# Attention phase: the staging buffers for the probability halves, the semaphores of their transposing DMAs, and the waits on both

A Trainium2 kernel in raw Bass, reviewed for correctness before it was run.

## The reference

~~~python
import numpy as np
import jax
import jax.numpy as jnp
def _softmax(x, axis=-1):
    return jax.nn.softmax(x, axis=axis)
def _gelu(x):
    return jax.nn.gelu(x, approximate=True)
def _silu(x):
    return jax.nn.silu(x)
def _sigmoid(x):
    return jax.nn.sigmoid(x)
def _layernorm(x, axis=-1, eps=1e-05):
    m = jnp.mean(x, axis=axis, keepdims=True)
    v = jnp.var(x, axis=axis, keepdims=True)
    return (x - m) / jnp.sqrt(v + eps)
def _scatter_add(tgt, idx, src, axis=0):
    return tgt.at[idx].add(src)
def _segment_sum(src, seg, n):
    return jax.ops.segment_sum(src, seg, n)
kernel_name = 'mk_seq_preln_d1_jaxref_r8_e99c20'
def setup_inputs(seed: int=0):
    np.random.seed(seed)
    _w = jnp.asarray
    def _L0_attn_setup():
        import jax, jax.numpy as jnp
        import numpy as np
        B, S, H = (1, 256, 512)
        NH = 32
        Q_LORA, KV_LORA = (192, 64)
        QK_NOPE, QK_ROPE = (128, 64)
        Q_HEAD = QK_NOPE + QK_ROPE
        V_HEAD = 128
        key = jax.random.key(seed)
        ks = jax.random.split(key, 12)
        def lin(k, out_d, in_d):
            s = 1.0 / np.sqrt(in_d)
            return jax.random.uniform(k, (out_d, in_d), jnp.float32, -s, s)
        return {'hidden_size': jax.random.normal(ks[0], (B, S, H), jnp.float32), 'Wq_c': lin(ks[1], Q_LORA, H), 'bq_c': jnp.zeros((Q_LORA,), jnp.float32), 'Wq_up': lin(ks[2], NH * Q_HEAD, Q_LORA), 'bq_up': jnp.zeros((NH * Q_HEAD,), jnp.float32), 'Wkv_c': lin(ks[3], KV_LORA + QK_ROPE, H), 'bkv_c': jnp.zeros((KV_LORA + QK_ROPE,), jnp.float32), 'Wkv_up': lin(ks[4], NH * (QK_NOPE + V_HEAD), KV_LORA), 'bkv_up': jnp.zeros((NH * (QK_NOPE + V_HEAD),), jnp.float32), 'Wo': lin(ks[5], H, V_HEAD), 'bo': jnp.zeros((H,), jnp.float32)}
    _L0_attn_in = _L0_attn_setup()
    def _L0_ffn_setup():
        import jax, jax.numpy as jnp
        import numpy as np
        import math
        D = 512
        TOKENS = (4, 256)
        P = 0.8
        def conn_dense(kernel, x):
            w = jnp.where(kernel, jnp.asarray(1.0, x.dtype), jnp.asarray(-1.0, x.dtype))
            return x @ w
        def ei_dense(x, kernel, scale, p):
            in_dim = x.shape[-1]
            ne = round(in_dim * p)
            x_exc = x[..., :ne]
            x_inh = x[..., ne:]
            xx = jnp.concatenate([x_exc, -p / (1.0 - p) * x_inh], axis=-1)
            return scale * conn_dense(kernel, xx)
        key = jax.random.key(seed)
        ks = jax.random.split(key, 4)
        x = jax.random.normal(ks[0], (*TOKENS, D), dtype=jnp.float32)
        k0 = jax.random.bernoulli(ks[1], 0.5, (D, D))
        k1 = jax.random.bernoulli(ks[2], 0.5, (D, D))
        k2 = jax.random.bernoulli(ks[3], 0.5, (D, D))
        s = jnp.asarray(1.0 / math.sqrt(D), dtype=jnp.float32)
        return {'x': x, 'k0': k0, 's0': s, 'k1': k1, 's1': s, 'k2': k2, 's2': s}
    _L0_ffn_in = _L0_ffn_setup()
    _d = {'L0_attn_hidden_size': _L0_attn_in['hidden_size'], 'L0_attn_Wq_c': _L0_attn_in['Wq_c'], 'L0_attn_bq_c': _L0_attn_in['bq_c'], 'L0_attn_Wq_up': _L0_attn_in['Wq_up'], 'L0_attn_bq_up': _L0_attn_in['bq_up'], 'L0_attn_Wkv_c': _L0_attn_in['Wkv_c'], 'L0_attn_bkv_c': _L0_attn_in['bkv_c'], 'L0_attn_Wkv_up': _L0_attn_in['Wkv_up'], 'L0_attn_bkv_up': _L0_attn_in['bkv_up'], 'L0_attn_Wo': _L0_attn_in['Wo'], 'L0_attn_bo': _L0_attn_in['bo'], 'L0_ffn_k0': _L0_ffn_in['k0'], 'L0_ffn_s0': _L0_ffn_in['s0'], 'L0_ffn_k1': _L0_ffn_in['k1'], 'L0_ffn_s1': _L0_ffn_in['s1'], 'L0_ffn_k2': _L0_ffn_in['k2'], 'L0_ffn_s2': _L0_ffn_in['s2']}
    _x0 = _d['L0_attn_hidden_size']
    _d['L0_attn_hidden_size'] = jax.random.normal(jax.random.fold_in(jax.random.key(seed), 1), (2, 1024, 512), dtype=_x0.dtype)
    del _x0
    return _d
def reference(L0_attn_hidden_size, L0_attn_Wq_c, L0_attn_bq_c, L0_attn_Wq_up, L0_attn_bq_up, L0_attn_Wkv_c, L0_attn_bkv_c, L0_attn_Wkv_up, L0_attn_bkv_up, L0_attn_Wo, L0_attn_bo, L0_ffn_k0, L0_ffn_s0, L0_ffn_k1, L0_ffn_s1, L0_ffn_k2, L0_ffn_s2):
    def _L0_attn_ref(hidden_size, Wq_c, bq_c, Wq_up, bq_up, Wkv_c, bkv_c, Wkv_up, bkv_up, Wo, bo):
        import jax, jax.numpy as jnp
        import numpy as np
        B, S, H = (1, 256, 512)
        NH = 32
        Q_LORA, KV_LORA = (192, 64)
        QK_NOPE, QK_ROPE = (128, 64)
        Q_HEAD = QK_NOPE + QK_ROPE
        V_HEAD = 128
        b, s, _ = hidden_size.shape
        q_c = hidden_size @ Wq_c.T + bq_c
        q = (q_c @ Wq_up.T + bq_up).reshape(b, s, NH, Q_HEAD).transpose(0, 2, 1, 3)
        kv = hidden_size @ Wkv_c.T + bkv_c
        kv_nope, kv_rope = (kv[..., :KV_LORA], kv[..., KV_LORA:])
        kvu = (kv_nope @ Wkv_up.T + bkv_up).reshape(b, s, NH, QK_NOPE + V_HEAD).transpose(0, 2, 1, 3)
        k_nope, v = (kvu[..., :QK_NOPE], kvu[..., QK_NOPE:])
        k_rope = jnp.broadcast_to(kv_rope[:, None, :, :], (b, NH, s, QK_ROPE))
        k = jnp.concatenate([k_nope, k_rope], axis=-1)
        scores = jnp.einsum('bhqd,bhkd->bhqk', q, k) / np.sqrt(Q_HEAD)
        attn = jax.nn.softmax(scores, axis=-1)
        o = jnp.einsum('bhqk,bhkv->bhqv', attn, v)
        out = jnp.einsum('bhsv,Hv->bsH', o, Wo) + bo
        return out
    def _L0_ffn_ref(x, k0, s0, k1, s1, k2, s2):
        import jax, jax.numpy as jnp
        import numpy as np
        import math
        D = 512
        TOKENS = (4, 256)
        P = 0.8
        def conn_dense(kernel, x):
            w = jnp.where(kernel, jnp.asarray(1.0, x.dtype), jnp.asarray(-1.0, x.dtype))
            return x @ w
        def ei_dense(x, kernel, scale, p):
            in_dim = x.shape[-1]
            ne = round(in_dim * p)
            x_exc = x[..., :ne]
            x_inh = x[..., ne:]
            xx = jnp.concatenate([x_exc, -p / (1.0 - p) * x_inh], axis=-1)
            return scale * conn_dense(kernel, xx)
        h = s0 * conn_dense(k0, x)
        h = jax.nn.relu(h) * 2.0
        h = ei_dense(h, k1, s1, P)
        h = jax.nn.relu(h) * 2.0
        return ei_dense(h, k2, s2, P)
    x = L0_attn_hidden_size
    x = x + _L0_attn_ref(_layernorm(x, axis=-1), L0_attn_Wq_c, L0_attn_bq_c, L0_attn_Wq_up, L0_attn_bq_up, L0_attn_Wkv_c, L0_attn_bkv_c, L0_attn_Wkv_up, L0_attn_bkv_up, L0_attn_Wo, L0_attn_bo)
    x = x + _L0_ffn_ref(_layernorm(x, axis=-1), L0_ffn_k0, L0_ffn_s0, L0_ffn_k1, L0_ffn_s1, L0_ffn_k2, L0_ffn_s2)
    return x
_drawn_inputs = setup_inputs
def setup_inputs(seed=0):
    import zlib
    import numpy as np
    out = dict(_drawn_inputs(seed))
    spreads = {'L0_attn_bq_c': (0.0, 0.8),
     'L0_attn_bq_up': (0.0, 0.8),
     'L0_attn_bkv_c': (0.0, 0.1),
     'L0_attn_bkv_up': (0.0, 0.1),
     'L0_attn_bo': (0.0, 0.1)}
    factors = {'L0_attn_Wq_c': 3.935, 'L0_attn_Wq_up': 3.698}
    for name, (base, spread) in spreads.items():
        noise = np.random.default_rng([zlib.crc32(name.encode()), seed]).standard_normal(out[name].shape)
        drawn = base * np.exp(spread * noise) if base else spread * noise
        out[name] = jnp.asarray(drawn.astype(out[name].dtype))
    for name, factor in factors.items():
        out[name] = (out[name] * factor).astype(out[name].dtype)
    return out
~~~

## The kernel before

This version passed the check below.

Parts that the change does not touch are left out, as marked.

~~~python
from contextlib import ExitStack
from functools import partial
import numpy as np
import concourse.bass as bass
from concourse import mybir
F32 = mybir.dt.float32
F32R = mybir.dt.float32r
F16 = mybir.dt.float16
U8 = mybir.dt.uint8
I32 = mybir.dt.int32
ACT = mybir.ActivationFunctionType
ALU = mybir.AluOpType
AX = mybir.AxisListType
ds = bass.ds
P = 128
NH = 32
NOPE, ROPE, VH = 128, 64, 128
QHEAD = NOPE + ROPE
QL, KVL = 192, 64
QB = QL - P
HID = 512
KT = HID // P
BATCH, SEQ = 2, 1024
TOK = BATCH * SEQ
TT = TOK // P
BLK = 512
NB = TOK // BLK
UN = BLK // P
KEYT = SEQ // P
NG = NB * NH
EPS = 1e-5
SCALE = float(1.0 / np.sqrt(QHEAD))
EXC = round(HID * 0.8)
INH = float(np.float32(-0.8 / (1.0 - 0.8)))
R_WK = QL
R_BK = R_WK + KVL
R_BQ = R_BK + 1
R_QR = R_BQ + 1
R_N = R_QR + 2 * ROPE
HG = 4
LIFT = float(12 * np.log(2.0))
NORM_MAX = 23.0
TINY = 1e-30
def f32(ap):
    return ap.bitcast(F32)
def prepare(nc, dram, keep):
    with ExitStack() as ctx:
        sb = lambda n, s, d=F32: ctx.enter_context(nc.sbuf_tensor(n, s, d))
        ps = lambda n: ctx.enter_context(nc.psum_tensor(n, [P, 512], F32))
        sem = lambda n: ctx.enter_context(nc.semaphore(n))
# ... lines 51 to 94 left out
        W = 66
        B0 = UN * KVL
        REACH, TERM, TOP = 3, 6, 7
# ... lines 98 to 100 left out
        block = ctx.enter_context(nc.Block())
        def turns(eng, head, turn):
            head(0)
            with eng.Fori(0, NB - 1) as n:
# ... lines 105 to 107 left out
        def _(pool):
# ... lines 109 to 121 left out
            for j in range(3):
                c = slice(j * P, (j + 1) * P)
                nc.gpsimd.tensor_tensor(wlL[:, :, c], wl[:, :, c], f32(wlH[:, :, c]), ALU.subtract).then_inc(wlL_ready, 1)
            def scale_rope(n, i):
                pool.wait_ge(raw_in[i], 16 * n + 16)
# ... lines 127 to 129 left out
            def low_latents(n, which):
                tok = ds(n * BLK, BLK)
                for j in which:
# ... lines 133 to 135 left out
                    nc.gpsimd.tensor_tensor(keep[part + "L"][0:rows, tok], src[0:rows, :], high if j == 0 else f32(high),
                                            ALU.subtract).then_inc(latent_low, 1)
            nc.gpsimd.memset(wsum[:], 0.0).then_inc(wsum_clear, 1)
            nc.gpsimd.memset(f32(split[1][:, :, 0, :]), 0.0).then_inc(wsum_clear, 1)
# ... lines 140 to 185 left out
        def _(pe):
            mm = nc.tensor.matmul
            def turned(n, tiles):
                for t in tiles:
                    pe.wait_ge(xnL_ready, UN * n + t + 1)
# ... lines 191 to 225 left out
            def turn(n, nxt):
# ... lines 227 to 238 left out
                else:
                    project(n, range(3))
                    turned(nxt, (0, 1))
                    absorb(n, 0)
                pe.wait_ge(n_out, n + 1)
                pe.wait_ge(proj_out, 3 * n + 2)
                if nxt is not None:
                    turned(nxt, (2, 3))
                turn_back(n)
                if nxt is not None:
                    absorb(n, 1)
            turns(pe, head, turn)
            pe.wait_ge(wc_ready, 1)
            pe.wait_ge(q_step, 1)
            mm(psA[0:NH, 0:1], bqk[:], ones[:], start=True, stop=True).then_inc(bsum_done, 1)
            banks = (psT[0], psT[1], psE, psF)
            for n in range(NB):
                tok, out = slice(n * BLK, (n + 1) * BLK), banks[n][0:NH, :]
                pe.wait_ge(latent_low, 3 * n + 4)
                mm(out, wcAH[:], keep["qaH"][:, tok], start=True, stop=False)
                mm(out, wcAH[:], keep["qaL"][:, tok], start=False, stop=False)
                mm(out, wcAL[:], keep["qaH"][:, tok], start=False, stop=False)
                mm(out, wcBHL[:], keep["qbH"][:, tok], start=False, stop=False)
                mm(out, wcBHL[:], keep["qbL"][:, tok], start=False, stop=True).then_inc(cT_done, 1)
                if n == 1:
                    pe.wait_ge(q_step, REACH)
                    pe.wait_ge(n_out, NB + 1)
                    mm(psN[:, B0 + 1:B0 + 2], ones_all[:], reach[:, 0:1], start=True, stop=True).then_inc(reach_done, 1)
                if n == 2:
                    pe.wait_ge(q_step, TERM)
                    pe.wait_ge(proj_out, 3 * NB)
                    mm(psB[0:1, 0:P], term[:], ident[:], start=True, stop=True).then_inc(term_turned, 1)
            pe.wait_ge(q_step, TOP)
            mm(psN[:, B0 + 2:B0 + 3], ones_all[0:1, :], top[0:1, :], start=True, stop=True).then_inc(top_spread, 1)
            for n in range(NB):
                pe.wait_ge(cT_out, n + 1)
# ... lines 275 to 278 left out
        def _(act):
# ... lines 280 to 282 left out
            def read_turned(n, tiles):
                for t in tiles:
                    act.wait_ge(xn_used, UN * n + t + 2)
                    nc.scalar.activation(xnH[:, :, t * P:(t + 1) * P], psT[t % 2][:].rearrange("p (k c) -> p k c", k=KT),
                                         ACT.Copy).then_inc(xnH_ready, 1)
            def read_absorbed(n, i):
                g = 2 * n + i
                act.wait_ge(absorbed, g + 1)
                act.wait_ge(split_done, g + 1)
                heads = ds(g * HG, HG)
                nc.scalar.activation(full[:, :, 0, 0:KVL], vA[:, :, 0:KVL], ACT.Copy, scale=SCALE)
                nc.scalar.activation(full[0:QB, :, 1, 0:KVL], vB[0:QB, :, 0:KVL], ACT.Copy, scale=SCALE)
                nc.scalar.activation(wcA[:, heads], vA[:, :, KVL], ACT.Copy, scale=SCALE)
                nc.scalar.activation(wcB[0:QB, heads], vB[0:QB, :, KVL], ACT.Copy, scale=SCALE)
                nc.scalar.activation(keep["beff"][0:KVL, heads], vB[QB:P, :, KVL + 1], ACT.Copy,
                                     scale=SCALE).then_inc(emptied, 1)
            def head(n):
# ... lines 300 to 302 left out
                act.wait_ge(w_in, 32)
                nc.scalar.activation(wlH[:], wl[:], ACT.Copy).then_inc(wlH_ready, 1)
                nc.scalar.activation(wabs[:, :, 0:P], wl[:, :, 0:P], ACT.Abs).then_inc(wabs_ready, 1)
                nc.scalar.activation(pbabs[:], pb[:], ACT.Abs).then_inc(wabs_ready, 1)
# ... lines 307 to 326 left out
            def turn(n, nxt):
# ... lines 328 to 339 left out
                else:
# ... lines 341 to 347 left out
                    squares(2 * n + 1, 1)
            turns(act, head, turn)
            act.wait_ge(bsum_done, 1)
            nc.scalar.activation(bsum[0:NH, :], psA[0:NH, 0:1], ACT.Copy).then_inc(bsum_out, 1)
            act.wait_ge(bsum_out, 1)
            act.wait_ge(q_step, 2)
# ... lines 354 to 359 left out
        def _(dve):
            v = nc.vector
            def norm(n):
# ... lines 363 to 377 left out
                for t in range(UN):
                    v.tensor_scalar(xn[:, t, :], rows(t), mv[:, t, 0:1], rstd[:, t:t + 1],
                                    ALU.subtract, ALU.mult).then_inc(xn_ready, 1)
            def low_turned(n, tiles):
                for t in tiles:
                    dve.wait_ge(xnH_ready, UN * n + t + 1)
                    at = (slice(None), slice(None), slice(t * P, (t + 1) * P))
                    v.tensor_tensor(xnL[at], psT[t % 2][:].rearrange("p (k c) -> p k c", k=KT), f32(xnH[at]),
                                    ALU.subtract).then_inc(xnL_ready, 1)
            def split_absorbed(n, i):
                g = 2 * n + i
# ... lines 389 to 399 left out
                dve.wait_ge(half_done, 2 * g + 1)
                v.tensor_tensor(low, full[:, :, 0, :], f32(high), ALU.subtract)
                dve.wait_ge(half_done, 2 * g + 2)
                v.tensor_tensor(split[i][QB:P, :, 2, :], full[0:QB, :, 1, :], f32(split[i][0:QB, :, 2, :]),
                                ALU.subtract).then_inc(split_done, 1)
            def scales_of_latents():
                dve.wait_ge(bound_done, 1)
# ... lines 407 to 434 left out
            def scale_of_queries():
                dve.wait_ge(bias_in, 16)
                v.tensor_scalar(keep["beff"][KVL:P, :], bqr[KVL:P, :], SCALE, None, ALU.mult).then_inc(q_step, 1)
                dve.wait_ge(q_step, 4)
                v.reduce_max(btop[:], keep["beff"][:], AX.X, apply_absolute_value=True).then_inc(q_step, 1)
                dve.wait_ge(q_step, 5)
                dve.wait_ge(reach_done, 1)
# ... lines 442 to 462 left out
            def turn(n, nxt):
# ... lines 464 to 469 left out
                    low_turned(nxt, (2, 3))
                split_absorbed(n, 1)
                if nxt is None:
                    dve.wait_ge(qbound_done, 1)
                    v.tensor_copy(rooted[:, 0:2], psT[0][:, 0:2]).then_inc(q_step, 1)
                    dve.wait_ge(emptied, groups + 1)
                    v.tensor_copy(wcAH[:], wcA[:]).then_inc(wc_high, 1)
                    v.tensor_copy(wcBHL[0:QB, :], wcB[0:QB, :]).then_inc(wc_high, 1)
                    dve.wait_ge(wc_high, 2)
                    v.tensor_tensor(wcAL[:], wcA[:], f32(wcAH[:]), ALU.subtract)
                    v.tensor_tensor(wcBHL[QB:P, :], wcB[0:QB, :], f32(wcBHL[0:QB, :]), ALU.subtract).then_inc(wc_ready, 1)
                dve.wait_ge(n_done, n + 1)
                four = psN[:, 0:UN * KVL].rearrange("p (u c) -> p u c", u=UN)
                kvn = keep["kvn"][:, ds(UN * n, UN), :]
                v.tensor_copy(kvn[:, :, 0:KVL], four).then_inc(n_high, 1)
                dve.wait_ge(n_high, n + 1)
                v.tensor_tensor(kvn[:, :, KVL:P], four, kvn[:, :, 0:KVL], ALU.subtract).then_inc(n_out, 1)
            turns(dve, head, turn)
            reach_of_queries()
            scale_of_queries()
            dve.wait_ge(c_done, 1)
            v.tensor_copy(keep["c_all"][:].rearrange("p (n h u) -> p n u h", n=NB, h=NH),
                          psA[:].rearrange("p (n u h) -> p n u h", n=NB, h=NH)).then_inc(c_ready, 1)
            dve.wait_ge(c_ready, 1)
            v.scalar_tensor_tensor(out=keep["c_lift"][:], in0=keep["c_all"][:], scalar=LIFT, in1=keep["c_all"][:],
                                   op0=ALU.add, op1=ALU.subtract)
SLOTS = 3
def attention(nc, dram, keep):
    with ExitStack() as ctx:
        sb = lambda n, s, d=F32: ctx.enter_context(nc.sbuf_tensor(n, s, d))
        sem = lambda n: ctx.enter_context(nc.semaphore(n))
        weff, weff_in = keep["weff"], keep["weff_in"]
        wv = [sb(f"wv{i}", [P, VH]) for i in range(2)]
        wvH, wvL = keep["wvH"], keep["wvL"]
        qef = [sb(f"qef{i}", [P, BLK]) for i in range(2)]
        qeH = [sb(f"qeH{i}", [P, BLK], F16) for i in range(3)]
        qeL = [sb(f"qeL{i}", [P, BLK], F16) for i in range(3)]
        halves = [sb(f"halves{i}", [P, 2, SEQ], F16) for i in range(UN)]
        PT = [sb(f"PT{i}", [P, 2 * KEYT, BLK], F16) for i in range(2)]
        wvs = sb("wv_scaled", [KVL, VH])
        onorm, onormH, onormL = (keep[n] for n in ("onorm", "onormH", "onormL"))
        row = [sb(f"recip_row{i}", [P, BLK]) for i in range(2)]
        mx, shift, rs, recip = (sb(n, [P, 2 * UN]) for n in ("mx", "shift", "rs", "recip"))
        row1, one2, sized = sb("row1", [P, KT, 2]), sb("one2", [P, 2]), sb("sized", [P, 2])
        bv, ones = sb("bv", [NH, VH]), sb("ones_row", [NH, BLK])
        unit = sb("unit_tile", [P, VH])
        S = ctx.enter_context(nc.psum_tensor("S", [P, SLOTS, SEQ], F32))
        O = ctx.enter_context(nc.psum_tensor("O", [P, BLK], F32))
        V = ctx.enter_context(nc.psum_tensor("V", [P, BLK], F32))
        wv_in = [sem(f"wv_in{i}") for i in range(2)]
        turned = [sem(f"turned{i}") for i in range(UN)]
        weff_next = [sem(f"weff_next{i}") for i in range(2)]
        names = ("bv_in", "ones_set", "scores_ready", "max_ready", "shift_ready", "probs_ready",
                 "high_out", "low_out", "recip_ready", "row_filled", "pv_done", "onorm_ready", "wv_done", "vsum_out",
                 "wv_split", "onorm_high", "onorm_low", "ffn_in", "row_ready", "bo_added", "projected0", "summed0",
                 "stats0", "std0_done", "rstd0_done", "sign_ready", "q_filled", "q_high", "q_copied", "q_low", "row_out")
        (bv_in, ones_set, scores_ready, max_ready, shift_ready, probs_ready, high_out, low_out,
         recip_ready, row_filled, pv_done, onorm_ready, wv_done, vsum_out,
         wv_split, onorm_high, onorm_low, ffn_in, row_ready, bo_added, projected0, summed0,
         stats0, std0_done, rstd0_done, sign_ready, q_filled, q_high, q_copied, q_low, row_out) = (sem(n) for n in names)
        ident = keep["ident"]
        projection = [V[:]] * (UN - 1) + [S[:, 0, 0:BLK]]
        block = ctx.enter_context(nc.Block())
        def steps(eng, body, after=2):
            for g in range(NG):
                body(g, g // NH, g % NH, g % 2)
            for g in range(NG, NG + after):
                body(g, NB, g - NG, g % 2)
        def exists(g):
            return 0 <= g < NG
        def turns(g, par):
            return g // 2 + 1
        @block.sync
        def _(sp):
            sp.dma_start(bv[:], dram["bv"]).then_inc(bv_in, 16)
            sp.dma_start(keep["x0"][:], dram["x"][0:BLK, :].rearrange("(t p) d -> p t d", p=P)).then_inc(ffn_in, 16)
            sp.dma_start(keep["wo"][:], dram["woT"]).then_inc(ffn_in, 16)
            sp.dma_start(keep["bo"][:], dram["bo"].partition_broadcast(P)).then_inc(ffn_in, 16)
            for j in range(3):
                sp.dma_start(keep["flags"][:, j], dram[f"k{j}"].rearrange("(k p) n -> p k n", p=P)).then_inc(ffn_in, 16)
                sp.dma_start(keep["sc"][:, j:j + 1], dram[f"s{j}"].partition_broadcast(P)).then_inc(ffn_in, 16)
            def turn(g, u, par):
                sp.wait_ge(low_out, UN * g + u + 1)
                sp.dma_start(PT[par][:, :, u * P:(u + 1) * P], halves[u][:].rearrange("p t s -> p (t s)"),
                             transpose=True).then_inc(turned[u], 16)
            def body(g, b, h, par):
                if exists(g):
                    if g >= 2:
                        sp.wait_ge(pv_done, g - 1)
                    for u in range(UN):
                        turn(g, u, par)
            steps(sp, body, after=0)
        @block.gpsimd
        def _(pool):
            copied = sem("wv_copied")
            nc.gpsimd.memset(ones[:], 1.0).then_inc(ones_set, 1)
            nc.gpsimd.memset(unit[:], 1.0).then_inc(ones_set, 1)
            pool.wait_ge(ones_set, 2)
            nc.gpsimd.tensor_scalar(unit[:], unit[:], keep["inv"][:], None, ALU.mult).then_inc(ones_set, 1)
            pool.wait_ge(ones_set, 3)
            row, row2 = keep["row"], keep["row2"]
            def rows():
                nc.gpsimd.memset(keep["eps4"][:], EPS)
                nc.gpsimd.memset(row[:], 1.0).then_inc(row_ready, 1)
                pool.wait_ge(row_ready, 1)
                nc.gpsimd.affine_select(out=row[:], in_=row[:], compare_op=ALU.is_ge, fill=INH, base=EXC - 1,
                                        pattern=[[-P, KT]], channel_multiplier=-1).then_inc(row_ready, 1)
                pool.wait_ge(row_ready, 2)
                nc.gpsimd.tensor_scalar(row2[:, :, 0], row[:], 2.0, None, ALU.mult).then_inc(row_ready, 1)
                nc.gpsimd.tensor_scalar(row2[:, :, 1], row[:], -1.0, None, ALU.mult).then_inc(row_ready, 1)
            def signed_rows():
                pool.wait_ge(sign_ready, 2)
# ... lines 582 to 596 left out
            def split_q(k):
                pool.wait_ge(q_copied, k + 1)
                nc.gpsimd.tensor_copy(qeH[k % 3][:], qef[k % 2][:]).then_inc(q_high, 1)
                pool.wait_ge(q_high, k + 1)
                nc.gpsimd.tensor_tensor(qeL[k % 3][:], qef[k % 2][:], qeH[k % 3][:], ALU.subtract).then_inc(q_low, 1)
            def load_weights(k):
                pool.wait_ge(q_filled, k - 1)
# ... lines 604 to 607 left out
            split_q(1)
            def body(g, b, h, par):
                if exists(g - 2) and exists(g - 1):
                    pool.wait_ge(onorm_ready, g - 1)
# ... lines 612 to 614 left out
                    pool.wait_ge(onorm_high, g - 1)
                    nc.gpsimd.tensor_tensor(onormL[:], onorm[0:KVL, :], f32(onormH[0:KVL, :]), ALU.subtract).then_inc(onorm_low, 1)
                if exists(g):
                    if g >= 2:
                        pool.wait_ge(wv_split, g - 1)
                    pool.dma_start(wv[par][:], dram["wv"][h]).then_inc(wv_in[par], 16)
                if exists(g + 3):
                    load_weights(g + 3)
                if exists(g - 1):
                    i = 1 - par
                    if g >= 3:
                        pool.wait_ge(wv_done, g - 2)
                    pool.wait_ge(wv_in[i], 16 * turns(g - 1, i))
                    nc.gpsimd.tensor_tensor(wvH[i][:], wv[i][:], unit[:], ALU.mult).then_inc(copied, 1)
                    nc.gpsimd.tensor_tensor(wvs[:], wv[i][0:KVL, :], unit[0:KVL, :], ALU.mult).then_inc(copied, 1)
                    pool.wait_ge(copied, 2 * g)
                    nc.gpsimd.tensor_tensor(wvL[i][:], wvs[:], f32(wvH[i][0:KVL, :]), ALU.subtract).then_inc(wv_split, 1)
                if exists(g + 2):
                    split_q(g + 2)
# ... lines 634 to 638 left out
        def _(pe):
            mm = nc.tensor.matmul
            def project_queries(nxt):
# ... lines 642 to 647 left out
                w = weff[i]
                mm(O[:], w[:, 0, :], keep["qaH"][:, tok], start=True, stop=False)
                mm(O[:], w[:, 0, :], keep["qaL"][:, tok], start=False, stop=False)
                mm(O[:], w[:, 1, :], keep["qaH"][:, tok], start=False, stop=False)
                mm(O[:], w[:, 2, :], keep["qbH"][:, tok], start=False, stop=False)
                mm(O[:], w[:, 2, :], keep["qbL"][:, tok], start=False, stop=True).then_inc(q_filled, 1)
            project_queries(0)
            for _ in range(8):
                mm(S[:, SLOTS - 1, 0:BLK], keep["kvTH"][:, 0:P], keep["kvTH"][:, 0:BLK], start=True, stop=True)
            pe.wait_ge(q_copied, 1)
            project_queries(1)
            def body(g, b, h, par):
                on = exists(g)
                batch = (g - 2) // NH // 2
                def scores(u):
                    t = UN * g + u
                    if u == 0:
                        pe.wait_ge(q_low, g + 1)
                    if t >= SLOTS:
                        pe.wait_ge(low_out, t - SLOTS + 1)
                    q = slice(u * P, (u + 1) * P)
                    for c in range(2):
                        keys = slice((b // 2) * SEQ + c * BLK, (b // 2) * SEQ + (c + 1) * BLK)
                        out = S[:, t % SLOTS, c * BLK:(c + 1) * BLK]
                        mm(out, qeH[g % 3][:, q], keep["kvTH"][:, keys], start=True, stop=False)
                        mm(out, qeH[g % 3][:, q], keep["kvTL"][:, keys], start=False, stop=False)
                        last = mm(out, qeL[g % 3][:, q], keep["kvTH"][:, keys], start=False, stop=True)
                    last.then_inc(scores_ready, 1)
                def values():
                    pe.wait_ge(row_out, g - 1)
                    if not on:
                        pe.wait_ge(onorm_ready, g - 2)
                    for u in range(UN):
                        pe.wait_ge(turned[u], 16 * (g - 1))
                    for kt in range(KEYT):
                        mm(O[:], keep["kvn"][:, batch * KEYT + kt, :], PT[par][:, kt, :], start=(kt == 0), stop=False)
                    for kt in range(KEYT):
                        half = slice(kt % 2 * KVL, (kt % 2 + 1) * KVL)
                        last = mm(O[half, :], keep["kvn"][:, batch * KEYT + kt, 0:KVL], PT[par][:, KEYT + kt, :],
                                  start=False, stop=(kt >= KEYT - 2))
                    last.then_inc(pv_done, 1)
                def output():
                    pe.wait_ge(wv_split, g - 1)
                    pe.wait_ge(onorm_high, g - 1)
                    pe.wait_ge(onorm_low, g - 1)
                    mm(V[:], wvH[par][:], onormH[:], start=False, stop=False)
                    mm(V[:], wvH[par][0:KVL, :], onormL[:], start=False, stop=False)
                    mm(V[:], wvL[par][:], onormH[0:KVL, :], start=False, stop=h == (1 if on else 0)).then_inc(wv_done, 1)
                def project_tile(t):
                    mm(projection[t], keep["vsum"][:, t * P:(t + 1) * P], keep["wo"][:], start=True,
                       stop=True).then_inc(projected0, 1)
                def repeat_row(k, out):
                    pe.wait_ge(recip_ready, k + 1)
                    for u in range(UN):
                        at = k % 2 * UN + u
                        last = nc.tensor.transpose(out[:, u * P:(u + 1) * P], recip[:, at:at + 1].broadcast_to((P, P)), ident[:])
                    last.then_inc(row_filled, 1)
                if on:
                    scores(0)
                if exists(g - 2) and exists(g - 1):
                    if exists(g + 1):
# ... lines 709 to 714 left out
                if g == NG:
                    pe.wait_ge(low_out, UN * NG - 1)
                    project_tile(UN - 1)
                if exists(g - 2):
# ... lines 719 to 721 left out
                if on:
# ... lines 723 to 734 left out
                    if h == 2:
                        if b:
                            pe.wait_ge(summed0, b)
                        else:
                            pe.wait_ge(bv_in, 16)
                            pe.wait_ge(ones_set, 1)
                        mm(V[:], bv[:], ones[:], start=True, stop=False)
                if exists(g - 2) and exists(g - 1):
                    output()
            steps(pe, body)
        @block.scalar
        def _(act):
            def copy_q(nxt):
                h, i = nxt % NH, nxt % 2
                act.wait_ge(q_filled, nxt + 1)
                if nxt >= 2:
                    act.wait_ge(q_low, nxt - 1)
                bias, factor = keep["beff"][:, h:h + 1], keep["qscale"][:, 0:1]
                nc.scalar.activation(qef[i][:], O[:], ACT.Identity, bias=bias, scale=factor).then_inc(q_copied, 1)
            nc.scalar.activation(rs[:, 0:1], keep["unscale"][:], ACT.Exp)
            copy_q(0)
            copy_q(1)
            def body(g, b, h, par):
                def exp(u):
                    t, col = UN * g + u, par * UN + u
                    act.wait_ge(shift_ready, t + 1)
                    nc.scalar.activation(S[:, t % SLOTS, :], S[:, t % SLOTS, :], ACT.Exp, bias=shift[:, col:col + 1],
                                         scale=keep["unscale"][:, 0:1],
                                         accum_out=rs[:, col:col + 1]).then_inc(probs_ready, 1)
                def high(u):
                    t = UN * g + u
                    act.wait_ge(probs_ready, t + 1)
                    if g:
                        act.wait_ge(turned[u], 16 * g)
                    nc.scalar.activation(halves[u][:, 0, :], S[:, t % SLOTS, :], ACT.Copy).then_inc(high_out, 1)
                def copy_row(out):
                    act.wait_ge(row_filled, g)
                    if g >= 3:
                        act.wait_ge(onorm_ready, g - 2)
                    nc.scalar.activation(row[1 - par][:], out, ACT.Copy).then_inc(row_out, 1)
                if exists(g):
                    for u in range(UN):
                        if u == 3 and exists(g + 2):
                            copy_q(g + 2)
                        exp(u)
                        if u == 3 and exists(g - 1):
                            copy_row(O[:])
                        high(u)
                if g == NG:
                    copy_row(S[:, 2, 0:BLK])
                    act.wait_ge(row_ready, 1)
                    act.wait_ge(stats0, 2 * UN)
                    nc.scalar.activation(keep["std0"][:], keep["mv0"][:, :, 1], ACT.Sqrt,
                                         bias=keep["eps4"][:]).then_inc(std0_done, 1)
            steps(act, body)
        @block.vector
        def _(dve):
            v = nc.vector
            def low(t):
                u = t % UN
                dve.wait_ge(high_out, t + 1)
                v.tensor_tensor(halves[u][:, 1, :], S[:, t % SLOTS, :], halves[u][:, 0, :], ALU.subtract).then_inc(low_out, 1)
            def body(g, b, h, par):
                on, one = exists(g), exists(g - 1)
                def maximum(u):
                    col, t = par * UN + u, UN * g + u
                    dve.wait_ge(scores_ready, t + 1)
                    v.reduce_max(mx[:, col:col + 1], S[:, t % SLOTS, :], AX.X, negate=True).then_inc(max_ready, 1)
                def shifted(u):
                    col = par * UN + u
                    at = slice(g * UN + u, g * UN + u + 1)
                    dve.wait_ge(max_ready, 4 * g + u + 1)
                    v.tensor_scalar(shift[:, col:col + 1], mx[:, col:col + 1], keep["unscale"][:, 0:1],
                                    keep["c_lift"][:, at], ALU.mult, ALU.add).then_inc(shift_ready, 1)
                def add_projection(t):
                    dve.wait_ge(bo_added, t + 1)
                    dve.wait_ge(projected0, t + 1)
                    v.tensor_tensor(keep["x0"][:, t, :], projection[t], keep["x0"][:, t, :], ALU.add).then_inc(summed0, 1)
                def statistics(t):
                    dve.wait_ge(summed0, t + 1)
                    v.bn_stats(keep["st0"][:, t, :], keep["x0"][:, t, :]).then_inc(stats0, 1)
                def signs():
                    sign, sc, factor = keep["sign"], keep["sc"], keep["factor"]
                    dve.wait_ge(ffn_in, 16 * 9)
                    v.tensor_scalar(sign[:], sc[:, 0:2], 0.0, 2.0, ALU.is_ge, ALU.mult).then_inc(sign_ready, 1)
                    dve.wait_ge(sign_ready, 1)
                    v.tensor_scalar(sign[:], sign[:], -1.0, None, ALU.add).then_inc(sign_ready, 1)
                    dve.wait_ge(sign_ready, 2)
                    v.tensor_tensor(sized[:], sc[:, 0:2], sign[:], ALU.mult).then_inc(sign_ready, 1)
# ... lines 824 to 828 left out
                def reciprocals():
                    dve.wait_ge(probs_ready, UN * g)
                    if g >= 3:
                        dve.wait_ge(row_filled, g - 2)
                    v.reciprocal(recip[:, (1 - par) * UN:(2 - par) * UN],
                                 rs[:, (1 - par) * UN:(2 - par) * UN]).then_inc(recip_ready, 1)
                def normalized():
                    dve.wait_ge(pv_done, g - 1)
                    dve.wait_ge(row_out, g - 1)
                    if g >= 3:
                        dve.wait_ge(onorm_low, g - 2)
                    v.tensor_tensor(onorm[:], O[:], row[par][:], ALU.mult).then_inc(onorm_ready, 1)
                if on:
                    for u in range(UN):
# ... lines 843 to 872 left out
                if g == NG:
# ... lines 874 to 876 left out
                    for t in range(UN):
                        v.tensor_scalar(keep["xn2"][:, t, :], keep["x0"][:, t, :], keep["mv0"][:, t, 0:1],
                                        keep["rstd0"][:, t:t + 1], ALU.subtract, ALU.mult)
                if g == NG + 1:
                    normalized()
# ... lines 882 to 884 left out
def feed_forward(nc, dram, keep):
    with ExitStack() as ctx:
        sb = lambda n, s, d=F32: ctx.enter_context(nc.sbuf_tensor(n, s, d))
        ps = lambda n: ctx.enter_context(nc.psum_tensor(n, [P, 512], F32))
        sem = lambda n: ctx.enter_context(nc.semaphore(n))
# ... lines 890 to 895 left out
        st, mv, std, rstd = sb("st4", [P, UN, 6]), sb("mv4", [P, UN, 2]), sb("std4", [P, UN]), sb("rstd4", [P, UN])
        aH = [sb(f"aH{i}", [P, KT, BLK], F16) for i in range(3)]
        aL = [sb(f"aL{i}", [P, KT, BLK], F16) for i in range(3)]
        L = [ps(f"L{i}") for i in range(4)]
        C = [ps(f"C{i}") for i in range(4)]
        x_in = [sem(f"x1_in{n}") for n in range(NB)]
        stored = [sem(f"stored{i}") for i in range(2)]
        names = ("projected", "turned", "layers_done", "last_high", "x_bo", "summed", "stats", "std4_done", "rstd4_done",
                 "normed", "high_in", "split_in", "relu_done", "split_h", "y_done", "last_ready", "last_low",
                 "last_out", "last_added")
        (projected, turned, layers_done, last_high, x_bo, summed, stats, std_done, rstd_done, normed, high_in, split_in,
         relu_done, split_h, y_done, last_ready, last_low, last_out, last_added) = (sem(n) for n in names)
        ident = keep["ident"]
        block = ctx.enter_context(nc.Block())
# ... lines 910 to 927 left out
        def _(pool):
            nc.gpsimd.tensor_copy(onormH[:], onorm[:]).then_inc(last_high, 1)
            pool.wait_ge(last_high, 1)
            nc.gpsimd.tensor_tensor(onormL[:], onorm[0:KVL, :], f32(onormH[0:KVL, :]), ALU.subtract).then_inc(last_low, 1)
            for n in range(1, NB):
                pool.wait_ge(x_in[n], 16)
# ... lines 934 to 938 left out
        def _(pe):
            mm = nc.tensor.matmul
            def last_output():
                pe.wait_ge(split_in, KT)
                pe.wait_ge(last_high, 1)
                pe.wait_ge(last_low, 1)
                mm(C[UN - 1][:], wvH[:], onormH[:], start=True, stop=False)
                mm(C[UN - 1][:], wvH[0:KVL, :], onormL[:], start=False, stop=False)
                mm(C[UN - 1][:], wvL[:], onormH[0:KVL, :], start=False, stop=True).then_inc(last_out, 1)
            def project(n):
                for t in range(UN):
# ... lines 950 to 952 left out
                    tok = slice(n * BLK + t * P, n * BLK + (t + 1) * P)
                    mm(C[t][:], vsum[:, tok], wo[:], start=True, stop=True).then_inc(projected, 1)
            def turn(n):
                if n:
                    pe.wait_ge(summed, UN * n)
                    pe.wait_ge(normed, UN * n)
                for k in range(KT):
                    for t in range(UN):
                        last = nc.tensor.transpose(C[k][:, t * P:(t + 1) * P], xn2[:, t, k * P:(k + 1) * P], ident[:])
                    last.then_inc(turned, 1)
            def hidden(n, layer, ready, base):
                for m in range(KT):
# ... lines 965 to 994 left out
        def _(act):
# ... lines 996 to 998 left out
            def high(n):
                for k in range(KT):
                    act.wait_ge(turned, KT * n + k + 1)
                    if n:
                        act.wait_ge(layers_done, 3 * KT * (n - 1) + KT)
                    nc.scalar.activation(aH[0][:, k, :], C[k][:], ACT.Copy).then_inc(high_in, 1)
            def relu(n, layer):
                for m in range(KT):
# ... lines 1007 to 1017 left out
        def _(dve):
            v = nc.vector
            def norm(n):
# ... lines 1021 to 1033 left out
                for t in range(UN):
                    v.tensor_scalar(xn2[:, t, :], tokens(n, t), mv[:, t, 0:1], rstd[:, t:t + 1],
                                    ALU.subtract, ALU.mult).then_inc(normed, 1)
            def low(n):
                for k in range(KT):
                    dve.wait_ge(high_in, KT * n + k + 1)
                    v.tensor_tensor(aL[0][:, k, :], C[k][:], aH[0][:, k, :], ALU.subtract).then_inc(split_in, 1)
            def split(n, layer):
                for m in range(KT):
                    dve.wait_ge(relu_done, 2 * KT * n + layer * KT + m + 1)
                    v.scalar_tensor_tensor(out=aL[layer + 1][:, m, :], in0=L[m][:], scalar=0.0, in1=aH[layer + 1][:, m, :],
                                           op0=ALU.max, op1=ALU.subtract).then_inc(split_h, 1)
            low(0)
            for n in range(NB):
# ... lines 1048 to 1063 left out
def layer(nc, dram):
    with ExitStack() as ctx:
        sb = lambda n, s, d=F32: ctx.enter_context(nc.sbuf_tensor(n, s, d))
        keep = {
# ... lines 1068 to 1072 left out
            "weff_in": [ctx.enter_context(nc.semaphore(f"weff_in{i}")) for i in range(2)],
# ... lines 1074 to 1115 left out
def kernel(**inputs):
# ... lines 1117 to 1120 left out
    dram = {n: nc.dram_tensor("in_" + n, v.shape, mybir.dt.from_np(v.dtype), kind="ExternalInput").ap()
            for n, v in arrays.items()}
    dram["out"] = nc.dram_tensor("out", (TOK, HID), F32, kind="ExternalOutput").ap()
    dram["weff"] = nc.dram_tensor("weff_scratch", (NH // HG, HG, P, 3 * P), F32, kind="Internal").ap()
# ... lines 1125 to 1129 left out
~~~

## The change

The attention phase stages each 128-query tile of probabilities as an fp16 high and low half in SBUF before a DMA transposes it into `PT`. This version raises the staging buffers from four to eight, so that ScalarE waits for the transpose eight tiles back instead of four and need not stall on recent DMA latency. The completion semaphores become one per group parity and query tile, so each still has a single transpose outstanding. The waits in `values` and `high` are recounted to match, and the arithmetic does not change.

~~~diff
--- before.py
+++ after.py
@@ -493,8 +493,9 @@
             dve.wait_ge(c_ready, 1)
             v.scalar_tensor_tensor(out=keep["c_lift"][:], in0=keep["c_all"][:], scalar=LIFT, in1=keep["c_all"][:],
                                    op0=ALU.add, op1=ALU.subtract)
 SLOTS = 3
+HB = 8
 def attention(nc, dram, keep):
     with ExitStack() as ctx:
         sb = lambda n, s, d=F32: ctx.enter_context(nc.sbuf_tensor(n, s, d))
         sem = lambda n: ctx.enter_context(nc.semaphore(n))
@@ -503,9 +504,9 @@
         wvH, wvL = keep["wvH"], keep["wvL"]
         qef = [sb(f"qef{i}", [P, BLK]) for i in range(2)]
         qeH = [sb(f"qeH{i}", [P, BLK], F16) for i in range(3)]
         qeL = [sb(f"qeL{i}", [P, BLK], F16) for i in range(3)]
-        halves = [sb(f"halves{i}", [P, 2, SEQ], F16) for i in range(UN)]
+        halves = [sb(f"halves{i}", [P, 2, SEQ], F16) for i in range(HB)]
         PT = [sb(f"PT{i}", [P, 2 * KEYT, BLK], F16) for i in range(2)]
         wvs = sb("wv_scaled", [KVL, VH])
         onorm, onormH, onormL = (keep[n] for n in ("onorm", "onormH", "onormL"))
         row = [sb(f"recip_row{i}", [P, BLK]) for i in range(2)]
@@ -516,9 +517,9 @@
         S = ctx.enter_context(nc.psum_tensor("S", [P, SLOTS, SEQ], F32))
         O = ctx.enter_context(nc.psum_tensor("O", [P, BLK], F32))
         V = ctx.enter_context(nc.psum_tensor("V", [P, BLK], F32))
         wv_in = [sem(f"wv_in{i}") for i in range(2)]
-        turned = [sem(f"turned{i}") for i in range(UN)]
+        turned = [sem(f"turned{i}") for i in range(2 * UN)]
         weff_next = [sem(f"weff_next{i}") for i in range(2)]
         names = ("bv_in", "ones_set", "scores_ready", "max_ready", "shift_ready", "probs_ready",
                  "high_out", "low_out", "recip_ready", "row_filled", "pv_done", "onorm_ready", "wv_done", "vsum_out",
                  "wv_split", "onorm_high", "onorm_low", "ffn_in", "row_ready", "bo_added", "projected0", "summed0",
@@ -549,10 +550,10 @@
                 sp.dma_start(keep["flags"][:, j], dram[f"k{j}"].rearrange("(k p) n -> p k n", p=P)).then_inc(ffn_in, 16)
                 sp.dma_start(keep["sc"][:, j:j + 1], dram[f"s{j}"].partition_broadcast(P)).then_inc(ffn_in, 16)
             def turn(g, u, par):
                 sp.wait_ge(low_out, UN * g + u + 1)
-                sp.dma_start(PT[par][:, :, u * P:(u + 1) * P], halves[u][:].rearrange("p t s -> p (t s)"),
-                             transpose=True).then_inc(turned[u], 16)
+                sp.dma_start(PT[par][:, :, u * P:(u + 1) * P], halves[(UN * g + u) % HB][:].rearrange("p t s -> p (t s)"),
+                             transpose=True).then_inc(turned[par * UN + u], 16)
             def body(g, b, h, par):
                 if exists(g):
                     if g >= 2:
                         sp.wait_ge(pv_done, g - 1)
@@ -677,9 +678,9 @@
                     pe.wait_ge(row_out, g - 1)
                     if not on:
                         pe.wait_ge(onorm_ready, g - 2)
                     for u in range(UN):
-                        pe.wait_ge(turned[u], 16 * (g - 1))
+                        pe.wait_ge(turned[par * UN + u], 16 * turns(g - 2, par))
                     for kt in range(KEYT):
                         mm(O[:], keep["kvn"][:, batch * KEYT + kt, :], PT[par][:, kt, :], start=(kt == 0), stop=False)
                     for kt in range(KEYT):
                         half = slice(kt % 2 * KVL, (kt % 2 + 1) * KVL)
@@ -763,11 +764,11 @@
                                          accum_out=rs[:, col:col + 1]).then_inc(probs_ready, 1)
                 def high(u):
                     t = UN * g + u
                     act.wait_ge(probs_ready, t + 1)
-                    if g:
-                        act.wait_ge(turned[u], 16 * g)
-                    nc.scalar.activation(halves[u][:, 0, :], S[:, t % SLOTS, :], ACT.Copy).then_inc(high_out, 1)
+                    if t >= HB:
+                        act.wait_ge(turned[(t - HB) % (2 * UN)], 16 * ((t - HB) // (2 * UN) + 1))
+                    nc.scalar.activation(halves[t % HB][:, 0, :], S[:, t % SLOTS, :], ACT.Copy).then_inc(high_out, 1)
                 def copy_row(out):
                     act.wait_ge(row_filled, g)
                     if g >= 3:
                         act.wait_ge(onorm_ready, g - 2)
@@ -790,11 +791,10 @@
         @block.vector
         def _(dve):
             v = nc.vector
             def low(t):
-                u = t % UN
                 dve.wait_ge(high_out, t + 1)
-                v.tensor_tensor(halves[u][:, 1, :], S[:, t % SLOTS, :], halves[u][:, 0, :], ALU.subtract).then_inc(low_out, 1)
+                v.tensor_tensor(halves[t % HB][:, 1, :], S[:, t % SLOTS, :], halves[t % HB][:, 0, :], ALU.subtract).then_inc(low_out, 1)
             def body(g, b, h, par):
                 on, one = exists(g), exists(g - 1)
                 def maximum(u):
                     col, t = par * UN + u, UN * g + u
~~~

## The check

The check is the build for the chip, then a run in the instruction-level simulator with its race detector on. The run must end, and the outputs must be finite and agree with the reference within bounds. The ways it can end:

A. it passes
B. a data race: two accesses to the same memory (SBUF, PSUM or DRAM) that nothing orders, a PSUM bank conflict among them
C. a semaphore race: a wait that different increments can meet, or an increment or clear that is not ordered with a wait and can change what the wait sees
D. deadlock or hang: instructions wait on each other for ever, whether the build finds the cycle, the simulator stops, or the run times out
E. NaN or inf turns up in an output or on the way
F. wrong values: finite, but they differ from the reference by more than the check allows
G. a read of memory that was never written or still holds another tile's data, or an access out of bounds
H. the build refuses the kernel: no space, an operand or instruction that the hardware rules do not allow, or a check of the builder such as low-precision accumulation
I. the chip stops the program with an error

## The review, before the run

Geometry: NG = 128 groups, UN = 4 tiles per group, t = 4g + u running 0 to 511, HB = 8. Because HB equals 2·UN, buffer `t % HB` and semaphore `par * UN + u` carry the same index.

**`halves[t % 8]`.**
- ACT writes plane 0 in `high`, DVE writes plane 1 in `low`, and the SP transpose reads both.
- Reuse by tile t needs the transpose of t−8 to be finished. The wait is `turned[(t - HB) % (2 * UN)]` against `16 * ((t - HB) // (2 * UN) + 1)`.
- For t = 8 that is `turned[0]` ≥ 16, the DMA of group 0, tile 0.
- For t = 511 it is index 503 % 8 = 7 and count 16·63 = 1008, the DMA of group 125, tile 3, which is the 63rd odd group.
- DVE's write is ordered behind that wait through `dve.wait_ge(high_out, t + 1)`. DVE's own read of plane 0 precedes the DMA through `low_out`. All three sites use the same buffer index.

**`turned`, PE side.**
- `values` at step g consumes group g−2 and waits for `16 * turns(g - 2, par)`, which is 16·((g−2)//2 + 1).
- At g = 2 this is 16. At g = 128 (par 0) and g = 129 (par 1) it is 1024, which matches 64 groups of each parity.
- `steps` passes `g % 2` in the two trailing steps as well. `turns` is defined in `attention` and is in scope.

**Two DMAs on one semaphore.** The Trainium skill's page "DMA: Bandwidth & Descriptors" warns that in-flight DMAs sharing a semaphore can fill each other's count.
- Groups g and g+2 share `turned[par * UN + u]`.
- The second DMA is issued after `low_out` for tile 4(g+2)+u. That follows `high` of that tile, which waited for the first DMA's full count.
- SP also waits for `pv_done` ≥ g+1 before group g+2, so PE's wait on the earlier value has passed. No wait can be met by a foreign increment.

**`PT[par]`.** `sp.wait_ge(pv_done, g - 1)` is unchanged and still protects the reads of group g−2. Group g+1 may now be transposed while group g is in flight, but it uses another `PT` and other `halves`. All transposes stay on the SP queue, so there is still one transposing stream.

**What ACT's removed wait might have guarded.** ACT used to know that the transposes of group g−1 were done. The other resources have their own waits:
- `row` has `onorm_ready, g - 2`.
- `qef` has `q_low, nxt - 1`.
- `O` has `q_filled` and `row_filled`.
- `S` slots have `low_out, t - SLOTS + 1`.
- `rs` is read in `reciprocals` at step g−1. It is rewritten at step g only after `copy_row` of step g−1 has waited for `row_filled`, which follows `recip_ready`.
- `shift` at g is written after DVE's `low` of earlier groups, hence after the `exp` that read it.

None of these is itself a wait on `turned`.

**Deadlock.** Each new wait is implied by an old one: t−8 replaces t−4, and PE waits for the same event. Program order is unchanged on every engine, so no new cycle can arise.

**Space.** This is the place that deserves the least trust, since much of `keep` is not shown.
- `halves` grows from 16 to 32 KiB per partition. `PT` takes 32 KiB; `qef`, `qeH`, `qeL`, `row`, `ones` and the rest take about 19 KiB. The attention scope totals about 83 KiB.
- `keep`, inferred from its uses: q latents 32, kvT 8, kvn 4, vsum 8, x0 8, xn2 8, flags 6, fp16 FFN signs 12, onorm set 6, weights and biases about 9, c_all and c_lift 4, small items about 2. That is about 107 KiB.
- The sum is near 190 KiB. The Trainium skill's page "SBUF — State Buffer" gives about 208 KiB usable, so it should fit with some 18 KiB spare.
- Four more semaphores leave the phase around 50, below the 256 on the core, of which some are reserved.

**Other.** Shapes and dtypes of the transpose are unchanged. No PSUM allocation moves. Every buffer is written by `high` and `low` before its DMA reads it. The numerics are the same operations on the same data. A stale `turned[u]` or `halves[u]` in code not shown is possible, but every visible use was converted.

Chances: A 0.87, B 0.03, C 0.02, D 0.02, E 0.005, F 0.01, G 0.01, H 0.03, I 0.005.

Forecast: A

## The result

The version passed the check. It also gave the right result on a Trainium2 chip.

## An earlier try

An earlier version of this change failed with a semaphore race:

~~~text
SemaphoreRace: PE (I-4777) waits for semaphore $155 turned0 >= 16, which can be met by SP (I-1025) (incremented it to 16) and also by SP (I-1033) (incremented it to 32): on hardware the wait may pass after either.
~~~

From that version to this one:

~~~diff
--- before.py
+++ after.py
@@ -512,19 +512,19 @@
         row = [sb(f"recip_row{i}", [P, BLK]) for i in range(2)]
         mx, shift, rs, recip = (sb(n, [P, 2 * UN]) for n in ("mx", "shift", "rs", "recip"))
         row1, one2, sized = sb("row1", [P, KT, 2]), sb("one2", [P, 2]), sb("sized", [P, 2])
         bv, ones = sb("bv", [NH, VH]), sb("ones_row", [NH, BLK])
         unit = sb("unit_tile", [P, VH])
         S = ctx.enter_context(nc.psum_tensor("S", [P, SLOTS, SEQ], F32))
         O = ctx.enter_context(nc.psum_tensor("O", [P, BLK], F32))
         V = ctx.enter_context(nc.psum_tensor("V", [P, BLK], F32))
         wv_in = [sem(f"wv_in{i}") for i in range(2)]
-        turned = [sem(f"turned{i}") for i in range(UN)]
+        turned = [sem(f"turned{i}") for i in range(2 * UN)]
         weff_next = [sem(f"weff_next{i}") for i in range(2)]
         names = ("bv_in", "ones_set", "scores_ready", "max_ready", "shift_ready", "probs_ready",
                  "high_out", "low_out", "recip_ready", "row_filled", "pv_done", "onorm_ready", "wv_done", "vsum_out",
                  "wv_split", "onorm_high", "onorm_low", "ffn_in", "row_ready", "bo_added", "projected0", "summed0",
                  "stats0", "std0_done", "rstd0_done", "sign_ready", "q_filled", "q_high", "q_copied", "q_low", "row_out")
         (bv_in, ones_set, scores_ready, max_ready, shift_ready, probs_ready, high_out, low_out,
          recip_ready, row_filled, pv_done, onorm_ready, wv_done, vsum_out,
          wv_split, onorm_high, onorm_low, ffn_in, row_ready, bo_added, projected0, summed0,
          stats0, std0_done, rstd0_done, sign_ready, q_filled, q_high, q_copied, q_low, row_out) = (sem(n) for n in names)
@@ -546,19 +546,19 @@
             sp.dma_start(keep["x0"][:], dram["x"][0:BLK, :].rearrange("(t p) d -> p t d", p=P)).then_inc(ffn_in, 16)
             sp.dma_start(keep["wo"][:], dram["woT"]).then_inc(ffn_in, 16)
             sp.dma_start(keep["bo"][:], dram["bo"].partition_broadcast(P)).then_inc(ffn_in, 16)
             for j in range(3):
                 sp.dma_start(keep["flags"][:, j], dram[f"k{j}"].rearrange("(k p) n -> p k n", p=P)).then_inc(ffn_in, 16)
                 sp.dma_start(keep["sc"][:, j:j + 1], dram[f"s{j}"].partition_broadcast(P)).then_inc(ffn_in, 16)
             def turn(g, u, par):
                 sp.wait_ge(low_out, UN * g + u + 1)
                 sp.dma_start(PT[par][:, :, u * P:(u + 1) * P], halves[(UN * g + u) % HB][:].rearrange("p t s -> p (t s)"),
-                             transpose=True).then_inc(turned[u], 16)
+                             transpose=True).then_inc(turned[par * UN + u], 16)
             def body(g, b, h, par):
                 if exists(g):
                     if g >= 2:
                         sp.wait_ge(pv_done, g - 1)
                     for u in range(UN):
                         turn(g, u, par)
             steps(sp, body, after=0)
         @block.gpsimd
         def _(pool):
@@ -673,19 +673,19 @@
                         mm(out, qeH[g % 3][:, q], keep["kvTH"][:, keys], start=True, stop=False)
                         mm(out, qeH[g % 3][:, q], keep["kvTL"][:, keys], start=False, stop=False)
                         last = mm(out, qeL[g % 3][:, q], keep["kvTH"][:, keys], start=False, stop=True)
                     last.then_inc(scores_ready, 1)
                 def values():
                     pe.wait_ge(row_out, g - 1)
                     if not on:
                         pe.wait_ge(onorm_ready, g - 2)
                     for u in range(UN):
-                        pe.wait_ge(turned[u], 16 * (g - 1))
+                        pe.wait_ge(turned[par * UN + u], 16 * turns(g - 2, par))
                     for kt in range(KEYT):
                         mm(O[:], keep["kvn"][:, batch * KEYT + kt, :], PT[par][:, kt, :], start=(kt == 0), stop=False)
                     for kt in range(KEYT):
                         half = slice(kt % 2 * KVL, (kt % 2 + 1) * KVL)
                         last = mm(O[half, :], keep["kvn"][:, batch * KEYT + kt, 0:KVL], PT[par][:, KEYT + kt, :],
                                   start=False, stop=(kt >= KEYT - 2))
                     last.then_inc(pv_done, 1)
                 def output():
                     pe.wait_ge(wv_split, g - 1)
@@ -760,19 +760,19 @@
                     t, col = UN * g + u, par * UN + u
                     act.wait_ge(shift_ready, t + 1)
                     nc.scalar.activation(S[:, t % SLOTS, :], S[:, t % SLOTS, :], ACT.Exp, bias=shift[:, col:col + 1],
                                          scale=keep["unscale"][:, 0:1],
                                          accum_out=rs[:, col:col + 1]).then_inc(probs_ready, 1)
                 def high(u):
                     t = UN * g + u
                     act.wait_ge(probs_ready, t + 1)
                     if t >= HB:
-                        act.wait_ge(turned[(t - HB) % UN], 16 * ((t - HB) // UN + 1))
+                        act.wait_ge(turned[(t - HB) % (2 * UN)], 16 * ((t - HB) // (2 * UN) + 1))
                     nc.scalar.activation(halves[t % HB][:, 0, :], S[:, t % SLOTS, :], ACT.Copy).then_inc(high_out, 1)
                 def copy_row(out):
                     act.wait_ge(row_filled, g)
                     if g >= 3:
                         act.wait_ge(onorm_ready, g - 2)
                     nc.scalar.activation(row[1 - par][:], out, ACT.Copy).then_inc(row_out, 1)
                 if exists(g):
                     for u in range(UN):
                         if u == 3 and exists(g + 2):
~~~

## Which parts matter

Each of these was run through the same check:

- the change without its part at lines 520 to 520 (from `turned = [sem(f"turned{i}") for i in range(UN)]`) of the kernel before: was refused by the build ("IndexError: list index out of range /   line 562, in _: steps(sp, body, after=0) /   line 536, in steps: body(g, g // NH, g % NH, g % 2)")
- the change without its part at lines 553 to 554 (from `sp.dma_start(PT[par][:, :, u * P:(u + 1) * P], halves[u][:].rearrange(`) of the kernel before: failed with a semaphore race ("SemaphoreRace: PE (I-4777) waits for semaphore $155 turned0 >= 16, which can be met by SP (I-1025) (incremented it to 16) and also by SP (I-1033) (incremented it to 32): on hardware the wait may pass after either.")
- the change without its part at lines 767 to 796 (from `if g:`) of the kernel before: read memory that it had not written, or went out of bounds ("RuntimeError: Attempt to read data for sbuf tensor halves4 (id: 111) accessed memory that's potentially conflicting with /   - x_all (line 48, ")

## Why

The change loosens one ordering and must replace everything that rested on it. In the kernel before, `if g: act.wait_ge(turned[u], 16 * g)` made ACT see the transpose of tile t−4 complete before it wrote tile t. SP issues tile t's DMA only after `sp.wait_ge(low_out, UN * g + u + 1)`, so consecutive DMAs on `turned[u]` could not overlap. With eight buffers ACT looks back eight tiles, and two groups of transposes may be in flight.

**Semaphore sharing.** This is the decisive place, and two runs show it.
- The earlier try kept four semaphores. Tile 0 of groups 0 and 1 both counted on `turned[0]`. Group 1 begins at t = 4, below `HB`, so its `high` had no `turned` wait, and SP's `pv_done` wait starts only at `g >= 2`. Nothing held back the second DMA until the first was complete.
- PE's wait at step 2, `16 * (g - 1)` = 16, could then be met by either. The tool said so: "turned0 >= 16, which can be met by SP (I-1025) (incremented it to 16) and also by SP (I-1033) (incremented it to 32)".
- The run that put back the old DMA lines in `turn` failed with the same message. Eight semaphores do not help if SP still counts on `turned[u]`.

In the passing version groups g and g+2 share `turned[par * UN + u]`. The later DMA follows `low_out` of its tile, which follows that tile's `high`. That `high` first waited with `act.wait_ge(turned[(t - HB) % (2 * UN)], 16 * ((t - HB) // (2 * UN) + 1))`. For t = 8 this is `turned[0]` ≥ 16, the transpose of tile 0. So the first DMA has its full count before the second can start, and `2 * UN` = `HB` makes buffer and semaphore move together.

**Counts in `values`.** `16 * turns(g - 2, par)` gives 16 at steps 2 and 3 and 1024 at steps 128 and 129. Each parity has 64 groups, so the last wait equals the last increment. Keeping the old `turned[u]` and `16 * (g - 1)` here alone was not run. By the visible lines it could not get past g = 4:
- SP issues group 4's DMAs only after its own `pv_done` ≥ 3.
- PE's third `pv_done` comes after its waits in `values` at g = 4.
- One of those waits would be `turned[0]` ≥ 48, the third even group, which is group 4. Each would wait for the other.

**Buffer index.** `high`, `low` and `turn` must agree on `t % HB`. The run with the old `high` and `low`, which also put back the old wait in `high`, shows one way they can disagree. Both writers stayed on `halves[0]` to `halves[3]`, while SP read `halves[(UN * g + u) % HB]`, which is `halves[4]` for group 1, tile 0. The tool refused the read of `halves4`.

**Semaphore list length.** With `range(UN)` the index `par * UN + u` reaches 4 in group 1, and the build stopped with "IndexError: list index out of range".

**`PT`.** `sp.wait_ge(pv_done, g - 1)` is unchanged and keeps group g from overwriting what PE still reads of group g−2.

**Space.** The larger `halves` was accepted by the build. How much SBUF is left is not shown.

The evidence does not settle whether the change is faster. Neither the `values` hunk nor the `HB` allocation was left out alone (not run). Nothing shown says whether two groups of transposes actually overlap on the chip.

## On a chip

A simulator pass does not show the real timing of two groups of transposes in flight; the chip run gave the right result, but how its DMAs overlapped is not shown. The Trainium skill's page "DMA: Bandwidth & Descriptors" warns that a semaphore shared by in-flight DMAs can reach its count early and that two transposing streams can corrupt each other silently. The code answers the first with `turned[par * UN + u]` and ACT's wait, and the second by issuing the transposes visible here only from SP.

## The review in hindsight

The forecast was right. The deciding step was under "Two DMAs on one semaphore": "The second DMA is issued after `low_out` for tile 4(g+2)+u. That follows `high` of that tile, which waited for the first DMA's full count." This is exactly the chain that the earlier try lacked between groups g and g+1. The review also counted the `values` wait to its end, 1024 at steps 128 and 129, and matched the buffer index at all three sites. The semaphore index and the buffer index are where the runs with a part left out fell over; the `values` wait was not left out alone in any run.

The result does not show a weighting to be off. The review named space as the place of least trust, on sizes partly inferred from names in `keep`, and gave semaphore races 0.02. The build accepted the space. The earlier try and one run with a part left out both failed on the semaphore, but the review's own argument had already closed that place for this version.

## What to carry to other kernels

When a buffer ring is deepened, list what the old reuse wait ordered besides the buffer itself. A completion semaphore that was safe with one DMA in flight can become a race once two may be outstanding on it and a wait asks for less than their total, so check that each semaphore waited for in that way still has a single DMA outstanding; here that took as many semaphores as buffers. Then check that issuer, every waiter and every user of the buffer switched to the new index together: the runs here failed when the list, the DMA or the writers stayed behind.
